# A change to a kernel

A Trainium2 kernel in Tile. Each change is traced through the code before it is run; then its result is given, and at the end why.

## The kernel

This version passes the check below. Lines that stand in the diff are not repeated here, as marked.

~~~python
from contextlib import ExitStack
import concourse.bass as bass
import concourse.tile as tile
from concourse import mybir
# ... lines 5 to 11 stand in the diff
ALU = mybir.AluOpType
AX = mybir.AxisListType
PSUM = bass.MemoryType.PSUM
# ... lines 15 to 25 stand in the diff
NEG = -1.0e30
# ... lines 27 to 32 stand in the diff
    mybir.EngineType.Activation,
    mybir.EngineType.Pool,
)
# ... lines 36 to 53 stand in the diff
    tc: tile.TileContext,
    x: bass.AP,
    wq: bass.AP,
    bq: bass.AP,
    wk: bass.AP,
    bk: bass.AP,
    wv: bass.AP,
    bv: bass.AP,
    wo: bass.AP,
    bo: bass.AP,
    w_gate: bass.AP,
    w_up: bass.AP,
    w_down: bass.AP,
    rope: bass.AP,
    out: bass.AP,
):
    nc = tc.nc
    B, T, E = x.shape
    I = w_gate.shape[0]
    NT = T // P
    NC = T // CH
    KE = E // P
# ... lines 76 to 90 stand in the diff
    ps_a = ctx.enter_context(tc.tile_pool(name="ps_a", bufs=1, space=PSUM))
    ps_m = ctx.enter_context(tc.tile_pool(name="ps_m", bufs=1, space=PSUM))
# ... lines 93 to 101 stand in the diff
                in_=part,
# ... lines 103 to 134 stand in the diff
        nc.scalar.dma_start(
            brows[i * NBLK : (i + 1) * NBLK], vec.rearrange("(n o) -> n o", n=NBLK)
        )
    bvb = const.tile([P, E], F32, name="bvb")
    bob = const.tile([P, E], F32, name="bob")
    nc.scalar.dma_start(bvb, bv.partition_broadcast(P))
    nc.scalar.dma_start(bob, bo.partition_broadcast(P))
# ... lines 142 to 150 stand in the diff
    wgT = const.tile([P, KE, I], F32, name="wgT")
    wuT = const.tile([P, KE, I], F32, name="wuT")
    wdT = const.tile([P, KI, E], F32, name="wdT")
    def small(cols, name):
        return ps_m.tile([P, CH], F32, tag="pm", name=name)[:, :cols]
    last = {}
    seen = 0
    def in_order():
        nonlocal seen
        made = nc.cur_bb.bb.instructions
        new = []
        for ins in reversed(made):
            if len(new) == len(made) - seen:
                break
            new.append(ins)
        for ins in reversed(new):
            if ins.engine not in ORDERED:
                continue
            if ins.engine in last:
                tc.add_manual_dep(
                    ins,
                    last[ins.engine],
                    mybir.DependencyInfo(
                        mybir.DependencyClass.NoSync, mybir.DependencyReason.DATA
                    ),
                    reason="order of tracing",
                )
            last[ins.engine] = ins.name
        seen = len(made)
    def deviation(pool, src):
        stats = pool.tile([P, 6], F32, tag="stats", name="stats")
        mv = pool.tile([P, 2], F32, tag="mv", name="mv")
        ve = pool.tile([P, 1], F32, tag="ve", name="ve")
        rstd = pool.tile([P, 1], F32, tag="rstd", name="rstd")
        nc.vector.bn_stats(stats, src)
        nc.vector.bn_aggr(mv, stats)
        nc.gpsimd.tensor_scalar(ve, mv[:, 1:2], LN_EPS, 1.0, ALU.add, ALU.mult)
        nc.gpsimd.tensor_tensor(rstd, ve, minus_half, ALU.pow)
        return mv, rstd
    def normed(dst, src, mv, rstd):
        nc.vector.tensor_scalar(dst, src, mv[:, 0:1], rstd, ALU.subtract, ALU.mult)
    def fp4(src, engine=nc.gpsimd, step_of=None):
        r, n = src.shape
        nb = n // BLOCK
        def blocks(t):
            return t.rearrange("p (n k) -> p n k", k=BLOCK)
        def spread(t):
            return t.unsqueeze(2).to_broadcast([r, nb, BLOCK])
        scale = ffn.tile([P, nb], F32, tag=f"scale{n}", name="scale")[:r]
        def scaled():
            inv = ffn.tile([P, nb], F32, tag=f"inv{n}", name="inv")[:r]
            nc.vector.tensor_reduce(
                scale, blocks(src), AX.X, ALU.max, apply_absolute_value=True
            )
            nc.vector.tensor_scalar(scale, scale, 1.0 / 6.0, 1e-12, ALU.mult, ALU.max)
            nc.vector.reciprocal(inv, scale)
            nc.gpsimd.tensor_scalar(inv, inv, NUDGE, 1.0, ALU.mult, ALU.mult)
            engine.tensor_tensor(blocks(src), blocks(src), spread(inv), ALU.mult)
        def rounded():
            if step_of:
                step = step_of("step")[:r, :n]
            else:
                step = ffn.tile([P, I], F32, tag="step", name="step", bufs=1)[:r, :n]
            nc.vector.tensor_scalar(
                step.bitcast(I32), src.bitcast(I32), EXPONENT, None, ALU.bitwise_and
            )
            nc.vector.tensor_scalar(step, step, 1.0, MAGIC, ALU.max, ALU.mult)
            engine.tensor_tensor(src, src, step, ALU.add)
# ... lines 219 to 226 stand in the diff
        pt = small(KE * E, "ptw").rearrange("p (k r o) -> p k r o", k=KE, r=KE)
        for k in range(KE):
            for r in range(KE):
                nc.tensor.transpose(pt[:, k, r, :], raw[:, r, k * P : (k + 1) * P], ident)
        put(pt.rearrange("p k r o -> p k (r o)"))
    def load_rounded(w, row, rows, col, cols, put):
        st = {}
        def load():
            raw = ffn.tile([P, E], F32, tag="xn", name="wr", bufs=2)[:rows, :cols]
            nc.sync.dma_start(raw, w[row : row + rows, col : col + cols])
            st["raw"] = raw
            st["scaled"], st["rounded"] = fp4(raw)
        def turn():
            pt = small(KE * P, "ptr").rearrange("p (k o) -> p k o", k=KE)
            for k in range(0, cols, P):
                n = min(P, cols - k)
                nc.tensor.transpose(
                    pt[:n, k // P, :rows], st["raw"][:, k : k + n], ident[:rows, :rows]
                )
            put(pt)
        return [
            (0, load),
            (3, lambda: st["scaled"]()),
            (2, lambda: st["rounded"]()),
            (4, turn),
        ]
    def weight_items():
        items = []
        for w, wT in ((w_gate, wgT), (w_up, wuT)):
            for row in range(0, I, P):
                rows = min(P, I - row)
                def put(pt, wT=wT, row=row, rows=rows):
                    nc.scalar.copy(wT[:, :, row : row + rows], pt[:, :, :rows])
                items.append(load_rounded(w, row, rows, 0, E, put))
        for row in range(0, E, P):
            for col in range(0, I, E):
                cols = min(E, I - col)
                def put(pt, row=row, col=col, cols=cols):
                    for k in range(0, cols, P):
                        n = min(P, cols - k)
                        nc.scalar.copy(
                            wdT[:n, (col + k) // P, row : row + P], pt[:n, k // P, :]
# ... lines 269 to 275 stand in the diff
            t = c * TPC + i
            if i == 0:
                xnTs[b, c] = pre.tile([P, KE, CH], F32, tag="xnT", name="xnT")
            st[i] = pre.tile([P, E], F32, tag="xn", name="xin", bufs=3)
            nc.sync.dma_start(st[i], x[b, t * P : (t + 1) * P, :])
        def spread(i):
            st[i] = st[i], *deviation(pre, st[i])
        def norm(i):
            st[i], *by = st[i]
            normed(st[i], st[i], *by)
        def turn(i):
            pt = small(KE * P, "ptx").rearrange("p (k o) -> p k o", k=KE)
            for k in range(KE):
                nc.tensor.transpose(pt[:, k, :], st[i][:, k * P : (k + 1) * P], ident)
            nc.scalar.copy(xnTs[b, c][:, :, i * P : (i + 1) * P], pt)
        steps = []
        for i in range(TPC + 3):
            for what, lag in ((turn, 3), (norm, 2), (spread, 1), (load, 0)):
                if 0 <= i - lag < TPC:
                    steps.append((1, lambda what=what, at=i - lag: what(at)))
        return steps
    def project_steps(b, c, blk):
        cols = slice(blk * P, (blk + 1) * P)
        st = {}
# ... lines 300 to 305 stand in the diff
                rope[:, c * 2 * CH : (c + 1) * 2 * CH],
            )
# ... lines 308 to 316 stand in the diff
                    lhsT=wqkT[:, k, i, cols],
                    rhs=xnT[:, k, :],
# ... lines 319 to 370 stand in the diff
                for k in range(KE):
                    nc.tensor.matmul(
                        pv[:, i, :],
                        lhsT=xnTs[b, c][:, k, i * P : (i + 1) * P],
                        rhs=wvT[:, k, cols],
                        start=(k == 0),
                        stop=(k == KE - 1),
                    )
            nc.vector.tensor_tensor(
                vs[c, blk][:, : TPC * HEADS * AUG].rearrange(
                    "p (i h e) -> p i h e", i=TPC, e=AUG
                )[:, :, :, 1:],
                pv.rearrange("p i (h e) -> p i h e", e=HD),
                bvb[:, cols]
                .rearrange("p (h e) -> p h e", e=HD)
                .unsqueeze(1)
                .to_broadcast([P, TPC, HEADS, HD]),
                ALU.add,
            )
        return [
            (0, begin),
            (4, lambda: product(0)),
            (1.5, lambda: turned(0)),
            (4.5, lambda: laid_out(0)),
            (4, lambda: product(1)),
            (1.5, lambda: turned(1)),
# ... lines 397 to 478 stand in the diff
            jj = (j % TPC) * P
# ... lines 480 to 502 stand in the diff
            v = vs[j // TPC, g // 2]
            off = offset(j)
            for d in range(2):
                for h in range(2):
# ... lines 507 to 514 stand in the diff
                    )
        def close():
            st["avs"] = att.tile([P, CH], F32, tag="avs", name="avs", bufs=1)
            nc.scalar.copy(st["avs"], st["av"])
        def divide():
            pt = small(CH, "pty").rearrange("p (i s d) -> p i s d", i=TPC, s=GROUP)
            for i in range(TPC):
                nc.tensor.transpose(
                    pt[:, i].rearrange("p s d -> p (s d)"),
                    st["avs"][:, i * P : (i + 1) * P],
                    ident,
                )
            den = att.tile([P, TPC, GROUP, 1], F32, tag="den", name="den")
            nc.vector.reciprocal(den, pt[:, :, :, 0:1])
            if g == 0:
                rows[b, c] = att.tile([P, TPC, E], F32, tag="y", name="y")
            wide = GROUP * HD
            nc.vector.tensor_tensor(
                rows[b, c][:, :, g * wide : (g + 1) * wide].rearrange(
                    "p i (s d) -> p i s d", d=HD
                ),
                pt[:, :, :, 1:AUG],
                den.to_broadcast([P, TPC, GROUP, HD]),
                ALU.mult,
# ... lines 539 to 550 stand in the diff
        for k0 in range(0, n, CH):
            pt = small(CH, "pth").rearrange("p (k o) -> p k o", o=P)
            full = min(TPC, (n - k0) // P)
            rest = min(CH, n - k0) - full * P
            for k in range(full + (rest > 0)):
                m = P if k < full else rest
                at = k0 + k * P
                nc.tensor.transpose(pt[:m, k, :], src[:, at : at + m], ident)
            k1 = k0 // P
            nc.scalar.copy(dst[:, k1 : k1 + full, :], pt[:, :full, :])
            if rest:
                nc.scalar.copy(dst[:rest, k1 + full, :], pt[:rest, full, :])
    def ffn_steps(b, c, i, last=False):
        st = {}
        t = c * TPC + i
        own = None
        def token(slot, tag, bufs):
            nonlocal own
# ... lines 569 to 575 stand in the diff
                return ffn.tile([P, KI * P], F32, tag=tag, name=tag, bufs=1)
            return exps.tile([P, 2 * CH], F32, tag="ex", name=tag)[:, : KI * P]
        def load():
            st["x0"] = token(0, "x0", 1)
            nc.sync.dma_start(st["x0"], x[b, t * P : (t + 1) * P, :])
        def turn_attended():
            nc.gpsimd.tensor_tensor(st["x0"], st["x0"], bob, ALU.add)
            st["yT"] = token(1, "xT", 2).rearrange("p (k o) -> p k o", k=KE)
            transposed(rows[b, c][:, i, :], st["yT"])
        def attended():
            po = small(E, "po")
            for k in range(KE):
                nc.tensor.matmul(
                    po,
                    lhsT=st["yT"][:, k, :],
                    rhs=woT[:, k, :],
                    start=(k == 0),
                    stop=(k == KE - 1),
                )
            st["x1"] = token(2, "x1", 2)
            nc.vector.tensor_tensor(st["x1"], po, st["x0"], ALU.add)
            st["by"] = deviation(ffn, st["x1"])
        def scaled():
            st["xn"] = token(3, "xn", 2)
            normed(st["xn"], st["x1"], *st["by"])
            first, st["rounded"] = fp4(
                st["xn"], step_of=(lambda _: token(0, "x0", 1)) if last else None
            )
            first()
        def turn_normed():
            st["xrT"] = token(1, "xT", 2).rearrange("p (k o) -> p k o", k=KE)
            transposed(st["xn"], st["xrT"])
        def gated(wT, what):
            pg = ps_s.tile([P, 2, CH], F32, tag="ps", name="pg")
            for half in range(2):
                for k in range(KE):
                    nc.tensor.matmul(
                        pg[:, half, :IH],
                        lhsT=st["xrT"][:, k, :],
                        rhs=wT[:, k, half * IH : (half + 1) * IH],
                        start=(k == 0),
                        stop=(k == KE - 1),
                    )
            if what == "gate":
                st["h"] = wide("h")[:, :I].rearrange("p (a n) -> p a n", a=2)
                nc.scalar.activation(st["h"], pg[:, :, :IH], AF.Tanh, scale=0.5)
                nc.vector.scalar_tensor_tensor(
                    st["h"], st["h"], 1.0, pg[:, :, :IH], ALU.add, ALU.mult
                )
            else:
                nc.vector.scalar_tensor_tensor(
                    st["h"], pg[:, :, :IH], 0.5, st["h"], ALU.mult, ALU.mult
                )
        def scaled_gated():
            st["hf"] = st["h"].rearrange("p a n -> p (a n)")
            first, st["rounded"] = fp4(
                st["hf"], nc.vector if last else nc.gpsimd, wide if last else None
            )
            first()
        def turn_gated():
            st["hrT"] = wide("hrT").rearrange("p (k o) -> p k o", k=KI)
            transposed(st["hf"][:, :CH], st["hrT"])
        def turn_rest():
            transposed(st["hf"][:, CH:], st["hrT"][:, TPC:, :])
        def down():
            po = small(E, "pd")
            for k in range(KI):
                n = min(P, I - k * P)
                nc.tensor.matmul(
                    po,
                    lhsT=st["hrT"][:n, k, :],
                    rhs=wdT[:n, k, :],
                    start=(k == 0),
                    stop=(k == KI - 1),
                )
            nc.vector.tensor_tensor(st["x1"], po, st["x1"], ALU.add)
            nc.sync.dma_start(out[b, t * P : (t + 1) * P, :], st["x1"])
        return [
            (0, load),
            (3, turn_attended),
            (1.5, attended),
            (3, scaled),
            (2, lambda: st["rounded"]()),
            (4, turn_normed),
            (1.5, lambda: gated(wgT, "gate")),
            (2, lambda: gated(wuT, "up")),
            (2, scaled_gated),
            (3, lambda: st["rounded"]()),
            (6, turn_gated),
            (1, turn_rest),
            (1.5, down),
        ]
    order = [(b, c) for b in range(B) for c in range(NC)]
    slots = NG * len(order)
    def run(steps):
        for step in steps:
            step()
            in_order()
    def placed(steps, lo, hi):
        lags = [lag for lag, _ in steps]
        lags[0] = 0
        at, out = 0, []
        for lag, step in zip(lags, (step for _, step in steps)):
# ... lines 679 to 684 stand in the diff
        if n:
# ... lines 686 to 703 stand in the diff
            divides.append(divide)
# ... lines 705 to 711 stand in the diff
        k, blk = divmod(m, NBLK)
        at, use = place[2 * m - 2], place[2 * m]
        lo = max(done, at + 0.3 * (place[2 * m - 1] - at))
        hi = use - 0.5
        if blk == 0:
            side += placed(norm_steps(*order[k]), done, lo)
        steps = project_steps(*order[k], blk)
        if order[k][1] == 0 and k:
            free = (place[2 * m - 1] + place[2 * m]) / 2
            side += placed(steps[:6], lo, free - 0.1)
            side += placed(steps[6:], free, free + 0.2)
        else:
            side += placed(steps, lo, hi)
        done = hi
    items = weight_items()
    share = 8.0 / (len(items) + 1)
    for i, steps in enumerate(items):
        side += placed(steps, i * share, (i + 1.9) * share)
    raw_o = []
    side.append((0.2, lambda: raw_o.append(load_plain(wo, "y", att))))
# ... lines 732 to 738 stand in the diff
    for k in range(len(order) - 1):
        lo = max(at, ready[k])
        last_k = NC - 1 if k < NC - 1 else len(order) - 1
        until = ready[last_k] if k < NC - 1 else end
        at = lo + (until - lo) / (last_k - k)
        if NG * k + 10 < slots:
            at = min(at, lo + (place[NG * k + 10] - lo) / 0.85)
        share = (at - lo) / TPC
        for i in range(TPC):
            side += placed(
                ffn_steps(*order[k], i), lo + i * share, lo + (i + 1.25) * share
# ... lines 750 to 759 stand in the diff
    pt = small(2 * NBLK, "ptb")
    nc.tensor.transpose(pt, brows, ident[: 2 * NBLK, : 2 * NBLK])
    nc.scalar.copy(bqk.rearrange("p a b -> p (a b)"), pt)
    run(rest[3:])
    transpose_plain(raw_k, lambda pt: nc.scalar.copy(wqkT[:, :, 1, :], pt))
    run([steps[1]])
    transpose_plain(raw_v, lambda pt: nc.scalar.copy(wvT, pt))
    run(steps[2:])
    run(step for _, step in sorted(main + side, key=lambda at: at[0]))
    tail = []
    at = [0, 0, 1.5, 5.5, 8, 11, 12, 14.5, 17.3, 20, 26.7, 27.2, 28.2]
    for i in range(TPC):
# ... lines 772 to 777 stand in the diff
    theta = np.float32(ROPE_BASE) ** (
        np.float32(-2.0) * np.arange(half, dtype=np.float32) / np.float32(HD)
    )
    theta = np.concatenate([theta, theta]).astype(np.float32)
    angle = np.arange(1, t + 1, dtype=np.float32)[:, None] * theta[None, :]
    sign = np.where(np.arange(HD) < half, -1.0, 1.0).astype(np.float32)
    both = np.stack([np.cos(angle), np.sin(angle) * sign], axis=1).astype(np.float32)
    both = both.reshape(t // CH, CH, 2, HD).transpose(3, 0, 2, 1).reshape(HD, -1)
    return np.ascontiguousarray(np.tile(both, (P // HD, 1)))
_INS = [
    "L0_attn_x",
    "L0_attn_Wq",
    "L0_attn_bq",
    "L0_attn_Wk",
    "L0_attn_bk",
    "L0_attn_Wv",
    "L0_attn_bv",
    "L0_attn_Wo",
    "L0_attn_bo",
    "L0_ffn_w_gate",
    "L0_ffn_w_up",
    "L0_ffn_w_down",
]
def kernel(**inputs):
    import numpy as _np
    import concourse.bacc as _bacc
    import concourse.tile as _tile
    from concourse import mybir as _mybir
    from concourse.bass_utils import run_bass_kernel_spmd as _run
    nc = _bacc.Bacc("TRN2", target_bir_lowering=False, num_devices=1)
    given = {name: _np.ascontiguousarray(inputs[name]) for name in _INS}
    shape = given["L0_attn_x"].shape
    given["rope"] = rope_table(shape[1])
    arrays, args = {}, []
    for name, a in given.items():
        arrays[f"in_{name}_dram"] = a
        args.append(
            nc.dram_tensor(
                f"in_{name}_dram", a.shape, _mybir.dt.from_np(a.dtype), kind="ExternalInput"
            ).ap()
        )
    args.append(
        nc.dram_tensor("out_0_dram", shape, _mybir.dt.float32, kind="ExternalOutput").ap()
    )
    with _tile.TileContext(nc) as tc:
        layer_kernel(tc, *args)
    r = _run(nc, [arrays], core_ids=[0])
    return r.results[0]["out_0_dram"]
~~~

## The check

Each version is built for the chip and then run in the instruction-level simulator with its race detector on. The run must end, and the outputs must be finite and agree with the reference within bounds. A version can fail by a data race, a semaphore race, a deadlock, NaN or inf, wrong values, a read of memory that it has not written, or a refusal by the build. The simulator fills memory that was never written with NaN and refuses most reads of bytes that still belong to an earlier tile. Tile gives a tile its slot at its first write; tiles of one tag take their slots in the order in which the code first writes them, while other ready work may be reordered; a deadlock over slots is found when the kernel is built.

## Change 1, to the kernel above

~~~diff
--- before.py
+++ after.py
@@ -5,7 +5,6 @@
 from concourse._compat import with_exitstack
 from concourse.masks import make_identity
 F32 = mybir.dt.float32
-F32R = mybir.dt.float32r
 BF16 = mybir.dt.bfloat16
 I32 = mybir.dt.int32
 AF = mybir.ActivationFunctionType
@@ -15,11 +14,10 @@
 P = 128
 N_HEAD = 16
 HD = 16
-SLOT = 32
-STRIP = 64
+STRIP = 32
+PARTS = 128 // STRIP
 GROUP = 4
 NG = N_HEAD // GROUP
-NDUO = N_HEAD // 2
 AUG = HD + 1
 ROPE_BASE = 2500
 LN_EPS = 1e-5
@@ -27,6 +25,7 @@
 CH = 512
 TPC = CH // P
 BLOCK = 16
+QRING = 6
 ORDERED = (
     mybir.EngineType.PE,
     mybir.EngineType.DVE,
@@ -36,18 +35,6 @@
 MAGIC = 1.5 * 2.0**22
 EXPONENT = 0x7F800000
 NUDGE = 1.0 - 1.5 * 2.0**-23
-def merged(*lists):
-    lists = [x for x in lists if x]
-    done = [0] * len(lists)
-    out = []
-    while any(d < len(x) for d, x in zip(done, lists)):
-        i = min(
-            (i for i in range(len(lists)) if done[i] < len(lists[i])),
-            key=lambda i: (done[i] + 0.5) / len(lists[i]),
-        )
-        out.append(lists[i][done[i]])
-        done[i] += 1
-    return out
 @with_exitstack
 def layer_kernel(
     ctx: ExitStack,
@@ -76,15 +63,10 @@
     KI = -(-I // P)
     IH = I // 2
     NBLK = E // P
-    DUOS = NDUO // NBLK
     HEADS = N_HEAD // NBLK
     const = ctx.enter_context(tc.tile_pool(name="const", bufs=1))
-    qry = ctx.enter_context(tc.tile_pool(name="qry", bufs=5))
-    spill = ctx.enter_context(
-        tc.tile_pool(name="spill", bufs=4, space=bass.MemoryType.DRAM)
-    )
     att = ctx.enter_context(tc.tile_pool(name="att", bufs=2))
-    exps = ctx.enter_context(tc.tile_pool(name="exps", bufs=4))
+    exps = ctx.enter_context(tc.tile_pool(name="exps", bufs=6))
     pre = ctx.enter_context(tc.tile_pool(name="pre", bufs=1))
     ffn = ctx.enter_context(tc.tile_pool(name="ffn", bufs=2))
     ps_s = ctx.enter_context(tc.tile_pool(name="ps_s", bufs=3, space=PSUM))
@@ -93,9 +75,9 @@
     ident = const.tile([P, P], F32, name="ident")
     make_identity(nc, ident)
     def triangle(name, sign):
-        full = pre.tile([P, 2, P], F32, tag="xnT", name="tri")
+        full = pre.tile([P, PARTS, P], F32, tag="xnT", name="tri")
         nc.gpsimd.memset(full, 0.0)
-        for strip in range(2):
+        for strip in range(PARTS):
             part = full[strip * STRIP : (strip + 1) * STRIP]
             nc.gpsimd.affine_select(
                 out=part,
@@ -103,32 +85,30 @@
                 compare_op=ALU.is_ge,
                 fill=NEG,
                 base=0,
-                pattern=[[-sign * STRIP, 2], [sign, P]],
+                pattern=[[-sign * STRIP, PARTS], [sign, P]],
                 channel_multiplier=-sign,
             )
-        t = const.tile([P, 2, P], BF16, name=name)
+        t = const.tile([P, PARTS, P], BF16, name=name)
         nc.vector.tensor_copy(t, full)
         return t
     mask_q = triangle("mask_q", 1)
     mask_k = triangle("mask_k", -1)
     pick = const.tile([P, STRIP], BF16, name="pick")
-    for strip in range(2):
+    for strip in range(PARTS):
         rows = slice(strip * STRIP, (strip + 1) * STRIP)
         nc.vector.tensor_copy(pick[rows], ident[rows, rows])
-    less = []
-    for d in range(2):
-        flat = pre.tile([P, P], F32, tag="cs", name="flat")
-        nc.gpsimd.memset(flat, 0.0)
-        for h in range(2):
-            r = STRIP * h + SLOT * d
-            nc.gpsimd.memset(flat[r : r + SLOT], -1.0)
-        t = const.tile([P, P], F32R, name=f"less{d}")
-        nc.vector.tensor_copy(t, flat)
-        less.append(t)
     minus_half = const.tile([P, 1], F32, name="minus_half")
     nc.gpsimd.memset(minus_half, -0.5)
-    mslots = const.tile([P, TPC, GROUP, SLOT], F32, name="mslots")
-    nc.gpsimd.memset(mslots, 0.0)
+    mslots = []
+    for n in range(2):
+        t = const.tile([P, TPC, GROUP, STRIP], F32, name=f"mslots{n}")
+        nc.gpsimd.memset(t, 0.0)
+        mslots.append(t)
+    qring = []
+    for n in range(QRING):
+        t = const.tile([P, CH], F32, name=f"qT{n}")
+        nc.gpsimd.memset(t, 0.0)
+        qring.append(t)
     bqk = const.tile([P, 2, NBLK], F32, name="bqk")
     brows = pre.tile([2 * NBLK, P], F32, tag="xn", name="brows", bufs=3)
     for i, vec in enumerate((bq, bk)):
@@ -142,9 +122,10 @@
     kTs, vs = {}, {}
     for c in range(NC):
         for blk in range(NBLK):
-            kTs[c, blk] = const.tile([P, DUOS, CH], F32R, name=f"kT{c}_{blk}")
             v = const.tile([P, TPC * HEADS * AUG + HD], F32, name=f"v{c}_{blk}")
             vs[c, blk] = v
+        for g in range(NG):
+            kTs[c, g] = const.tile([P, CH], F32, name=f"kT{c}_{g}")
     wqkT = const.tile([P, KE, 2, E], F32, name="wqkT")
     wvT = const.tile([P, KE, E], F32, name="wvT")
     woT = const.tile([P, KE, E], F32, name="woT")
@@ -219,8 +200,8 @@
             engine.tensor_tensor(src, src, step, ALU.subtract)
             engine.tensor_tensor(blocks(src), blocks(src), spread(scale), ALU.mult)
         return scaled, rounded
-    def load_plain(w, tag, pool=pre):
-        raw = pool.tile([P, KE, E], F32, tag=tag, name="wraw")
+    def load_plain(w, tag, pool=pre, bufs=None):
+        raw = pool.tile([P, KE, E], F32, tag=tag, name="wraw", bufs=bufs)
         nc.sync.dma_start(raw, w.rearrange("(r p) i -> p r i", p=P))
         return raw
     def transpose_plain(raw, put):
@@ -269,7 +250,8 @@
                         )
                 items.append(load_rounded(w_down, row, P, col, cols, put))
         return items
-    xnTs, qTs = {}, {}
+    xnTs, qTs, maxima = {}, {}, {}
+    groups = [(b, c, g) for b in range(B) for c in range(NC) for g in range(NG)]
     def norm_steps(b, c):
         st = {}
         def load(i):
@@ -300,6 +282,8 @@
         def begin():
             if b == 0:
                 nc.gpsimd.memset(vs[c, blk], 1.0)
+                for g in range(2 * blk, 2 * blk + 2):
+                    nc.gpsimd.memset(kTs[c, g], -1.0)
             st["cs"] = pre.tile([P, 2, CH], F32, tag="cs", name="cs")
             nc.sync.dma_start(
                 st["cs"].rearrange("p s q -> p (s q)"),
@@ -308,9 +292,7 @@
         def product(i):
             xnT = xnTs[b, c]
             pj = ps_s.tile([P, 2, CH], F32, tag="ps", name="pj")[:, 0, :]
-            qb = pre.tile([P, CH], F32, tag="high", name="qb")
-            t1 = pre.tile([P, CH], F32, tag="t1", name="t1")
-            t2 = pre.tile([P, CH], F32R, tag="t2", name="t2")
+            qb = pre.tile([P, CH], F32, tag="qb", name="qb")
             for k in range(KE):
                 nc.tensor.matmul(
                     pj,
@@ -319,52 +301,28 @@
                     start=(k == 0),
                     stop=(k == KE - 1),
                 )
-            bias = bqk[:, i, blk : blk + 1]
-            nc.scalar.activation(qb, pj, AF.Identity, bias=bias)
-            nc.vector.scalar_tensor_tensor(
-                t1, pj, bias, st["cs"][:, 0, :], ALU.add, ALU.mult
-            )
-            st["turned"] = qb, t1, t2
+            nc.scalar.activation(qb, pj, AF.Identity, bias=bqk[:, i, blk : blk + 1])
+            st["qb"] = qb
         def turned(i):
-            qb, t1, t2 = st["turned"]
-            swapped = t2.bitcast(F32)
-            nc.vector.stream_shuffle(swapped, qb, [n ^ (HD // 2) for n in range(32)])
-            nc.gpsimd.tensor_tensor(swapped, swapped, st["cs"][:, 1, :], ALU.mult)
-            nc.gpsimd.tensor_tensor(t1, t1, swapped, ALU.add)
+            t1 = pre.tile([P, CH], F32, tag="t1", name="t1", bufs=2)
+            t2 = pre.tile([P, CH], F32, tag="t2", name="t2")
+            nc.vector.stream_shuffle(t2, st["qb"], [n ^ (HD // 2) for n in range(32)])
+            nc.gpsimd.tensor_tensor(t1, st["qb"], st["cs"][:, 0, :], ALU.mult)
+            nc.gpsimd.tensor_tensor(t2, t2, st["cs"][:, 1, :], ALU.mult)
+            nc.gpsimd.tensor_tensor(t1, t1, t2, ALU.add)
+            st["turned"] = t1
         def laid_out(i):
-            _, t1, t2 = st["turned"]
-            high = pre.tile([P, CH], F32R, tag="high", name="high")
-            nc.scalar.copy(high, t1)
-            nc.gpsimd.tensor_tensor(t2, t1, high.bitcast(F32), ALU.subtract)
-            parts = spill.tile([DUOS, 2, 2, HD, CH], F32, tag="parts", name="parts")
-            for part, src in enumerate((high, t2)):
-                nc.sync.dma_start(
-                    parts[:, :, part].rearrange("d h e q -> (d h) e q"), src.bitcast(F32)
-                )
-            per = DUOS // 2
-            if i == 0:
-                for half in range(2):
-                    qTs[b, c, 2 * blk + half] = qry.tile(
-                        [P, per, CH], F32R, tag="qT", name="qT"
+            for g in range(2 * blk, 2 * blk + 2):
+                if i == 0:
+                    n = groups.index((b, c, g))
+                    assert n < QRING or groups[n - QRING] in maxima
+                    qTs[b, c, g] = qring[n % QRING]
+                dst = kTs[c, g] if i else qTs[b, c, g]
+                for s in range(GROUP):
+                    at = HD * (GROUP * (g % 2) + s)
+                    nc.sync.dma_start(
+                        dst[STRIP * s : STRIP * s + HD], st["turned"][at : at + HD]
                     )
-            for h in range(2):
-                for half in range(2):
-                    at = STRIP * h + SLOT * half
-                    if i == 0:
-                        for pair in range(2):
-                            nc.sync.dma_start(
-                                qTs[b, c, 2 * blk + pair][at : at + SLOT].bitcast(F32),
-                                parts[per * pair : per * (pair + 1), h].rearrange(
-                                    "d s e q -> (s e) d q"
-                                ),
-                            )
-                    else:
-                        src = parts[:, h, half].rearrange("d e q -> e d q")
-                        for twice in range(2):
-                            to = at + HD * twice
-                            nc.sync.dma_start(
-                                kTs[c, blk][to : to + HD].bitcast(F32), src
-                            )
         def values():
             pv = small(CH, "pv").rearrange("p (i o) -> p i o", i=TPC)
             for i in range(TPC):
@@ -397,82 +355,87 @@
             (4.5, lambda: laid_out(1)),
             (1, values),
         ]
-    def strips(t, h, *rest):
-        return t[(slice(STRIP * h, STRIP * (h + 1)), *rest)]
-    def masked(sc, h, col, mask):
-        for half in range(2):
-            at = STRIP * half
-            nc.tensor.matmul(
-                sc[:, h, col + at : col + at + STRIP],
-                lhsT=strips(mask, h, half),
-                rhs=strips(pick, h),
-                start=False,
-                stop=(half == 1),
-            )
-    maxima = {}
+    def strip(t, s, rows, *rest):
+        return t[(slice(STRIP * s, STRIP * s + rows), *rest)]
+    def masked(sc, d, col, mask):
+        for u in range(PARTS):
+            at = col + STRIP * u
+            for h in range(2):
+                nc.tensor.matmul(
+                    sc[:, h, at : at + STRIP],
+                    lhsT=strip(mask, 2 * d + h, STRIP, u),
+                    rhs=strip(pick, 2 * d + h, STRIP),
+                    start=False,
+                    stop=(u == PARTS - 1),
+                )
+    half_used = 1
+    def half_of(pair):
+        nonlocal half_used
+        half_used = pair.pop(pair.index(1 - half_used) if 1 - half_used in pair else 0)
+        return half_used
     def max_steps(b, c, g):
         steps = []
         st = {}
-        def one(i, kc, d):
+        slots = mslots[g % 2]
+        def one(i, kc, pair):
             qT = qTs[b, c, g]
-            kT = kTs[kc, g // 2]
-            if "mx" not in st:
-                st["mx"] = att.tile([P, TPC, 2, 2], F32, tag="mx", name="mx")
-            if (kc, d) == (0, 0) and c:
-                st["parts"] = att.tile([P, 2, 2, NC], F32, tag="parts", name="parts", bufs=3)
-            duo = 2 * (g % 2) + d
+            kT = kTs[kc, g]
+            if kc == 0 and len(pair) == 2 and c:
+                st["parts"] = att.tile([P, GROUP, NC], F32, tag="parts", name="parts", bufs=3)
+            d = half_of(pair)
+            last = kc == c and not pair
+            heads = slice(2 * d, 2 * d + 2)
             cols = CH if kc < c else (i + 1) * P
             sc = ps_s.tile([P, 2, CH], F32, tag="ps", name="sc")
             for h in range(2):
                 nc.tensor.matmul(
                     sc[:, h, :cols],
-                    lhsT=strips(qT, h, d, slice(i * P, (i + 1) * P)),
-                    rhs=strips(kT, h, duo, slice(0, cols)),
+                    lhsT=strip(qT, 2 * d + h, HD, slice(i * P, (i + 1) * P)),
+                    rhs=strip(kT, 2 * d + h, HD, slice(0, cols)),
                     start=True,
                     stop=(kc < c),
                 )
-            if kc == c:
-                for h in range(2):
-                    masked(sc, h, cols - P, mask_q)
-            dst = st["mx"][:, i, :, d : d + 1] if c == 0 else st["parts"][:, :, d, kc : kc + 1]
-            nc.vector.tensor_reduce(dst, sc[:, :, :cols], AX.X, ALU.max)
-            if c and (kc, d) == (c, 1):
-                nc.vector.tensor_reduce(
-                    st["mx"][:, i].rearrange("p h d -> p (h d)"),
-                    st["parts"][:, :, :, : c + 1].rearrange("p h d k -> p (h d) k"),
-                    AX.X,
-                    ALU.max,
-                )
-        def split():
-            mx = st["mx"].rearrange("p i h d -> p i (h d)")
-            nc.vector.tensor_copy(mslots[:, :, :, 0].bitcast(F32R), mx)
-            nc.vector.tensor_tensor(mslots[:, :, :, 1], mx, mslots[:, :, :, 0], ALU.subtract)
+            def then():
+                if kc == c:
+                    masked(sc, d, cols - P, mask_q)
+                dst = st["parts"][:, heads, kc] if c else slots[:, i, heads, HD]
+                nc.vector.tensor_reduce(dst, sc[:, :, :cols], AX.X, ALU.max)
+                if c and last:
+                    nc.vector.tensor_reduce(
+                        slots[:, i, :, HD], st["parts"][:, :, : c + 1], AX.X, ALU.max
+                    )
+            return then
         def turn():
-            pt = small(CH, "ptm").rearrange("p (i q) -> p i q", i=TPC)
+            pt = small(CH, "ptm")
+            nc.tensor.matmul(pt, lhsT=ident, rhs=qTs[b, c, g], start=True, stop=False)
             for i in range(TPC):
-                nc.tensor.transpose(
-                    pt[:, i, :], mslots[:, i].rearrange("p s d -> p (s d)"), ident
-                )
-            mT = att.tile([P, CH], F32R, tag="mT", name="mT")
-            nc.scalar.copy(mT, pt.rearrange("p i q -> p (i q)"))
-            maxima[b, c, g] = mT
+                nc.tensor.matmul(
+                    pt[:, i * P : (i + 1) * P],
+                    lhsT=slots[:, i].rearrange("p s d -> p (s d)"),
+                    rhs=ident,
+                    start=False,
+                    stop=(i == TPC - 1),
+                )
+            qm = att.tile([P, CH], F32, tag="qm", name="qm", bufs=3)
+            nc.scalar.copy(qm, pt)
+            maxima[b, c, g] = qm
         for i in range(TPC):
             for kc in range(c + 1):
-                for d in range(2):
-                    steps.append(lambda i=i, kc=kc, d=d: one(i, kc, d))
-        return steps, split, turn
+                pair = [0, 1]
+                for _ in range(2):
+                    steps.append(lambda i=i, kc=kc, pair=pair: one(i, kc, pair))
+        return steps, turn
     rows = {}
     def value_steps(b, c, g):
         nk = TPC * (c + 1)
         st = {}
         def offset(j):
             return max(0, j - TPC * c) * P
-        def score(j, d):
-            qT = qTs[b, c, g]
-            kT = kTs[j // TPC, g // 2]
-            mT = maxima[b, c, g]
+        def score(j, pair):
+            kT = kTs[j // TPC, g]
+            qm = maxima[b, c, g]
+            d = half_of(pair)
             off = offset(j)
-            duo = 2 * (g % 2) + d
             sc = ps_s.tile([P, 2, CH], F32, tag="ps", name="sx")
             ex = exps.tile([P, 2, CH], F32, tag="ex", name="ex")
             st[j, d] = ex
@@ -480,23 +443,18 @@
             for h in range(2):
                 nc.tensor.matmul(
                     sc[:, h, off:],
-                    lhsT=strips(kT, h, duo, slice(jj, jj + P)),
-                    rhs=strips(qT, h, d, slice(off, CH)),
+                    lhsT=strip(kT, 2 * d + h, AUG, slice(jj, jj + P)),
+                    rhs=strip(qm, 2 * d + h, AUG, slice(off, CH)),
                     start=True,
-                    stop=False,
-                )
-            for h in range(2):
-                nc.tensor.matmul(
-                    sc[:, h, off:],
-                    lhsT=strips(less[d], h),
-                    rhs=strips(mT, h, slice(off, CH)),
-                    start=False,
                     stop=(j < TPC * c),
                 )
-            if j >= TPC * c:
-                for h in range(2):
-                    masked(sc, h, off, mask_k)
-            nc.scalar.activation(ex[:, :, off:], sc[:, :, off:], AF.Exp, scale=HD**-0.5)
+            def then():
+                if j >= TPC * c:
+                    masked(sc, d, off, mask_k)
+                nc.scalar.activation(
+                    ex[:, :, off:], sc[:, :, off:], AF.Exp, scale=HD**-0.5
+                )
+            return then
         def weigh(j):
             if j == 0:
                 st["av"] = ps_a.tile([P, CH], F32, tag="av", name="av")
@@ -507,8 +465,8 @@
                     s = 2 * d + h
                     at = ((j % TPC) * HEADS + GROUP * (g % 2) + s) * AUG
                     nc.tensor.matmul(
-                        st["av"][SLOT * s : SLOT * (s + 1), off:],
-                        lhsT=v[:, at : at + SLOT],
+                        st["av"][STRIP * s : STRIP * (s + 1), off:],
+                        lhsT=v[:, at : at + STRIP],
                         rhs=st[j, d][:, h, off:],
                         start=(j == 0),
                         stop=(j == nk - 1),
@@ -539,12 +497,13 @@
             )
         steps = []
         for j in range(nk):
-            for d in range(2):
-                steps.append(lambda j=j, d=d: score(j, d))
+            pair = [0, 1]
+            for _ in range(2):
+                steps.append((True, lambda j=j, pair=pair: score(j, pair)))
             if j:
-                steps.append(lambda j=j: weigh(j - 1))
-        steps.append(lambda: weigh(nk - 1))
-        steps.append(close)
+                steps.append((False, lambda j=j: weigh(j - 1)))
+        steps.append((False, lambda: weigh(nk - 1)))
+        steps.append((False, close))
         return steps, divide
     def transposed(src, dst):
         n = src.shape[1]
@@ -569,7 +528,7 @@
             if not last:
                 return ffn.tile([P, E], F32, tag=tag, name=tag, bufs=bufs)
             if own is None:
-                own = qry.tile([P, TPC, E], F32, tag="qT", name="own")
+                own = att.tile([P, TPC, E], F32, tag="own", name="own", bufs=TPC)
             return own[:, slot, :]
         def wide(tag):
             if not last:
@@ -679,6 +638,25 @@
             at += lag
             out.append((lo + (hi - lo) * at / max(sum(lags), 1), step))
         return out
+    def woven(ms, vs):
+        ms = list(ms)
+        count = sum(score for score, _ in vs)
+        total, seen, out = len(ms), 0, []
+        for score, step in vs:
+            if not score:
+                out.append([step])
+                continue
+            seen += 1
+            n = len(ms) - (total - round(total * seen / count))
+            out.append([step] + ms[:1][:n])
+            out += [ms[m : min(m + 2, n)] for m in range(1, n, 2)]
+            ms = ms[n:]
+        out += [ms[n : n + 2] for n in range(0, len(ms), 2)]
+        def abreast(firsts):
+            for then in [first() for first in firsts]:
+                if then:
+                    then()
+        return [lambda firsts=firsts: abreast(firsts) for firsts in out]
     place = [0]
     for n in range(slots + 1):
         cost = 0.4 * (order[n // NG][1] + 1) if n < slots else 0
@@ -686,18 +664,18 @@
             cost += 0.6 * (order[(n - 1) // NG][1] + 1)
         place.append(place[-1] + cost)
     main = []
-    left, before, behind, divides = [], [], [], []
+    left, before, behind, divides, divided = [], [], [], [], []
     for n in range(slots + 1):
-        now, end = [], []
+        now = []
         if n < slots:
-            now, split, turn = max_steps(*order[n // NG], n % NG)
-            end = [split]
-        lead = merged(now[:4], behind)
+            now, turn = max_steps(*order[n // NG], n % NG)
         late = 8 if n < slots else 0
         values = before[: len(before) - late]
+        steps = woven(now[:4], behind) + left
         behind = before[len(before) - late :]
-        steps = lead + left + divides[n - 2 : n - 1] * (n > 1)
-        steps += merged(now[4:], values) + end
+        rest = woven(now[4:], values)
+        rest[3:3] = divides[n - 2 : n - 1] * (n > 1)
+        steps += rest
         if n < slots:
             left = [turn]
             before, divide = value_steps(*order[n // NG], n % NG)
@@ -705,7 +683,10 @@
         else:
             steps.append(divides[-1])
         lo, hi = place[n : n + 2]
-        main += [(lo + (hi - lo) * i / len(steps), step) for i, step in enumerate(steps)]
+        for i, step in enumerate(steps):
+            main.append((lo + (hi - lo) * i / len(steps), step))
+            if step in divides:
+                divided.append(main[-1][0])
     side = []
     done = 0.1
     for m in range(1, NBLK * len(order)):
@@ -732,7 +713,7 @@
     side.append(
         (1.0, lambda: transpose_plain(raw_o[0], lambda pt: nc.scalar.copy(woT, pt)))
     )
-    ready = [(place[NG * k + NG + 1] + place[NG * k + NG + 2]) / 2 for k in range(len(order) - 1)]
+    ready = [divided[NG * k + NG - 1] + 0.01 for k in range(len(order) - 1)]
     ready[0] = max(ready[0], 8.2)
     end = place[slots]
     at = 0
@@ -750,10 +731,10 @@
             )
     rest = [step for _, step in norm_steps(*order[0])]
     run([rest[0]])
-    raw_q = load_plain(wq, "t1")
+    raw_q = load_plain(wq, "t1", bufs=2)
     run(rest[1:3])
     steps = [step for _, step in project_steps(*order[0], 0)]
-    raw_k = load_plain(wk, "high")
+    raw_k = load_plain(wk, "qb")
     run([steps[0]])
     raw_v = load_plain(wv, "t2")
     transpose_plain(raw_q, lambda pt: nc.scalar.copy(wqkT[:, :, 0, :], pt))
@@ -772,6 +753,7 @@
         for n, (_, step) in enumerate(ffn_steps(*order[-1], i, True)):
             tail.append((at[n] + i * (3.5 if n < 6 else 9.5), step))
     run(step for _, step in sorted(tail, key=lambda at: at[0]))
+    print("FREE", __import__("concourse.tile").tile.free_sbuf_bytes_per_partition(tc))
 def rope_table(t):
     import numpy as np
     half = HD // 2
~~~

### Trace

1. The hunks, in order:
- Constants: F32R, SLOT and NDUO go; STRIP becomes 32, PARTS 4, QRING 6.
- `merged` goes. Pools `qry` and `spill` (DRAM) go; `exps` has 6 bufs.
- Masks become `[P, 4, P]` BF16; `less` goes; there are two `mslots`, and six `qring` tiles set to 0.
- `kTs` is now one F32 `[P, CH]` per (c, g), set to -1.0 in `begin` when b == 0.
- `product`, `turned`, `laid_out`: tags `qb`, `t1` (2 bufs), `t2`; SBUF-to-SBUF DMAs of 16 rows per head.
- `max_steps`, `value_steps`: each step returns a `then`; `turn` builds `qm` (3 bufs).
- `own` moves to `att`, bufs TPC. `woven` and `abreast` replace `merged`; `ready` comes from `divided`; a print is added.

2. Layout. E = 16*16 = 256, so KE = 2, NBLK = 2 and HEADS = 8. For g = 1, s = 3, `at = HD * (GROUP * (g % 2) + s)` is 112, and rows 112:128 of block 0 are head 7. The destination is rows 96:112 of the strip tile. Rows 112:128 keep 0 in `qring` and -1.0 in `kTs`. Row 32s+16 of kT is therefore written before the 17-row read in `score`.

3. `turn`. The ident matmul with `start=True` covers all 512 columns, then four matmuls with `start=False` add slices of 128. The Trainium skill's PSUM page says a matmul without the first flag adds where the bit is set, and the first one set them all. Output row 32s+16 gets 0 + max and rows 0:16 get q + 0. `score` then gives k.q - max, which is the intended sum.

4. Row tiles. Do two row tiles write one bank? Head h of pair d uses strip 2d+h and bank h of its own `sc`; the other d has another `sc` tile. `masked` uses the same strip 2d+h on bank h. Within one `sc` tile no bank is shared between row tiles.

5. Query ring. Group n takes `qring[n % 6]`, and `assert n < QRING or groups[n - QRING] in maxima` needs the turn of n-6. For n = 2m and 2m+1 the later such turn lies in slot 2m-4, while `lo` is at least place[2m-2]. The assert holds, and the values read `qm`, not the ring.

6. K reuse across batches. With `free` at the middle of slot 2m-1, it is enough that the last weigh of group 2m-3 is traced earlier. The tail of eight entries is S S W S S W W close, so it fills indices 0 to 7 of the slot. In the short case of 8 + 1 + 6 = 15 entries, close stands at 7/15 = 0.467, below 0.5. The old keys are read before they are overwritten.

7. `woven` and `abreast`. `for then in [first() for first in firsts]` runs every first half, then the second halves. Question: does any second half look up something that a later first half has rebound? In `one`, kc, d and `last` are fixed in the first half, but `then` says `dst = st["parts"][:, heads, kc]`, looked up late. The first half of another step runs `st["parts"] = att.tile(...)` when `kc == 0 and len(pair) == 2 and c`. This is harmful only if the last step of query tile i stands in one list before the first step of i+1.

8. Slots 0 to 3 have c = 0 and never use `parts`. T is not printed; a second chunk is assumed from the `NC` machinery. Slot 4 is then (b 0, c 1, g 0), with TPC*(c+1)*2 = 16 max steps: indices 0-3 for i=0, 4-7 for i=1, 8-11 for i=2, 12-15 for i=3. The lead weaves `now[:4]` with four scores, one each, so each max step stands alone with a score.

9. The rest of slot 4 is `woven(now[4:], values)`. `before` is group 3 with c = 0, nk = 4: 8 scores, 4 weighs and close, 13 entries. Less 8 leaves five: S S S S W, so count = 4 and total = 12.
- seen 1: n = 12 - (12 - 3) = 3: [S, 4], then [5, 6], both in i=1.
- seen 2: n = 9 - (12 - 6) = 3: [S, 7], then [8, 9], both in i=2.
- seen 3: n = 6 - (12 - 9) = 3: [S, 10], then [11, 12].
- seen 4: n = 3: [S, 13], then [14, 15].
The list [11, 12] straddles i=2 and i=3.

10. Run [11, 12]. The first half of 11 leaves `pair` empty, kc = 1 = c, so `last` is True. The first half of 12 has i=3, kc=0, len(pair) == 2 and rebinds `st["parts"]` to a new tile. The `then` of 11 writes its two heads at column kc=1 into the new tile. It next reduces `st["parts"][:, :, : c + 1]`, all four heads and both columns. Column 0 has no writer yet, because the `then` of 12 comes afterwards; column 1 lacks the other two heads.

11. Do those bytes hold anything legal? Tag `parts` has 3 bufs, and i=0, 1, 2 took three slots, so the i=3 tile reuses one with an earlier tile's bytes. Six of the eight floats per partition were not written under the new tile. The reduce reads them, and nothing traced before it fills them. The DVE order added by `in_order` follows tracing, so it cannot move step 12's reduce ahead.

12. Remaining places. `qm` with 3 bufs has at most two live: group n's is made after the lead that finishes n-1. `mslots[g % 2]` is turned in slot n+1 while that slot writes the other one. Space: two chunks lose about 16 KiB of keys and 20 KiB of `qry`, and gain 12 (ring), 8 (`exps`), 16 (`own`) and a few more, some 6 KiB net by a rough count; the base total cannot be formed from the printed lines. The printed helper `free_sbuf_bytes_per_partition` cannot be judged here.

13. Weighing. The straddled `parts` lookup follows from Python order and is met on every schedule once c = 1 exists. A build refusal over space or the print is possible but unsupported. The likely first failure is the reduce in slot 4 reading bytes of `parts` that its tile never wrote. NaN or wrong maxima would follow only if that read were let through.

Verdict before the run: it reads memory that it has not written, or goes out of bounds (chance of passing: 5 in 100).

### Result

The version read memory that it had not written, or went out of bounds.

~~~text
RuntimeError: Attempt to read data for sbuf tensor parts_1645 (id: 210) accessed memory that's potentially conflicting with
  - parts_1376 (line 384, id: 185)
~~~

## Trying a fix

Step 10 found it: step 12's first half rebinds `st["parts"]` before step 11's `then` reduces. The refused tensor `parts_1645` (id 210) is the new tile; `parts_1376` (line 384, id 185) is the earlier tile whose bytes remain in the slot, as step 11 describes.

~~~diff
--- before.py
+++ after.py
@@ -385,4 +385,5 @@
             d = half_of(pair)
             last = kc == c and not pair
+            parts = st.get("parts")
             heads = slice(2 * d, 2 * d + 2)
             cols = CH if kc < c else (i + 1) * P
@@ -399,9 +400,9 @@
                 if kc == c:
                     masked(sc, d, cols - P, mask_q)
-                dst = st["parts"][:, heads, kc] if c else slots[:, i, heads, HD]
+                dst = parts[:, heads, kc] if c else slots[:, i, heads, HD]
                 nc.vector.tensor_reduce(dst, sc[:, :, :cols], AX.X, ALU.max)
                 if c and last:
                     nc.vector.tensor_reduce(
-                        slots[:, i, :, HD], st["parts"][:, :, : c + 1], AX.X, ALU.max
+                        slots[:, i, :, HD], parts[:, :, : c + 1], AX.X, ALU.max
                     )
             return then
~~~

Each `then` now keeps the tile of its own query tile, so every reduce sees all four heads and every key column written. `score` already holds `sc`, `ex` and `d` in locals. At most two `parts` tiles are open against 3 bufs, and no space is added. What remains is a second fault that the first hid, in values, the key overwrite of a later batch or the query ring; steps 3 to 6 make that unlikely. Chance of passing: 87 in 100.

The patched version passed the check.

The run confirms that with `parts` bound in the first half the check passes; the patched version was not run on a chip. The patch cures the fault: each reduce takes its own query tile's four heads. It adds no ordering, and `woven`, `abreast` and the pairing stay as the change made them. The three edits were tested together. The printed code shows no other deferred lookup to mend: `score` already holds `sc`, `ex` and `d` in locals.

## Why change 1 failed

The deciding rule comes from the check: it refuses most reads of bytes that still belong to an earlier tile, the reduce's among them. The misdirected lookup itself is Python's: a closure looks up a dictionary entry when it is called, not when it is made. Before the change `one` had no `then`: each step finished its lookups, its write and any reduce before the next step ran, so the last step of a query tile reduced `st["parts"]` before the first step of the next query tile rebound it.

A chip would reduce stale values into the row maximum (not run). That shift is common to all keys of a query and cancels in the division unless `Exp` leaves its range, so harm to the output is unclear.

The trace in hindsight. The forecast of the failure was right. Steps 9 to 11 decided it, and they hold on a recount. Step 1 is too broad where it says each step of `value_steps` returns a `then`, since `weigh` and `close` return none. Step 8 assumed a second chunk because T is not printed; the message settles that, since the tag `parts` is used only for c above 0. Step 12 left the base space total and the print helper open. The run got as far as a read of tile data, and the patched version passed with both unchanged, so neither was a fault. The pass also shows that the first fault hid no second one that this check finds.

To carry over. When a step is split into a first half and a deferred closure that may run after other first halves, check each dictionary entry or shared name the closure looks up late for rebinding by any code that runs between the first half and the closure, above all where one tile's last step meets the next tile's first.
